# A change to a kernel

A Trainium2 kernel in Tile for eight cores. Each change is traced through the code before it is run; then its result is given, and at the end why.

## The inputs

From the reference program:

~~~python
kernel_name = 'mk_prb_d1_jaxref_r8_336b27'
_drawn_inputs = setup_float32
def setup_float32(seed: int=0):
    np.random.seed(seed)
    _w = jnp.asarray
    def _L0_attn_setup():
        import jax, jax.numpy as jnp
        import numpy as np
        EPS = 1e-06
        def _rmsnorm(x, scale):
            var = jnp.mean(jnp.square(x), axis=-1, keepdims=True)
            return x * jax.lax.rsqrt(var + EPS) * scale
        key = jax.random.key(0)
        ks = jax.random.split(key, 6)
        B, S, D, H, Dh = (2, 256, 128, 16, 64)
        x = jax.random.normal(ks[0], (B, S, D), dtype=jnp.float32)
        norm_scale = jnp.ones((D,), dtype=jnp.float32)
        wq = jax.random.normal(ks[1], (D, H, Dh), dtype=jnp.float32) / np.sqrt(D)
        wk = jax.random.normal(ks[2], (D, H, Dh), dtype=jnp.float32) / np.sqrt(D)
        wv = jax.random.normal(ks[3], (D, H, Dh), dtype=jnp.float32) / np.sqrt(D)
        w_out = jax.random.normal(ks[4], (H, Dh, D), dtype=jnp.float32) / np.sqrt(H * Dh)
        b_out = jnp.zeros((D,), dtype=jnp.float32)
        return {'x': x, 'norm_scale': norm_scale, 'wq': wq, 'wk': wk, 'wv': wv, 'w_out': w_out, 'b_out': b_out}
    _L0_attn_in = _L0_attn_setup()
    def _L0_ffn_setup():
        import jax, jax.numpy as jnp
        import numpy as np
        EMB, HID, E, TOPK = (128, 512, 8, 2)
        key = jax.random.key(0)
        ks = jax.random.split(key, 10)
        s = 0.02
        return {'x': jax.random.normal(ks[0], (4, 256, EMB), jnp.float32), 'rw1': s * jax.random.normal(ks[1], (EMB, HID), jnp.float32), 'rb1': jnp.zeros((HID,), jnp.float32), 'rw2': s * jax.random.normal(ks[2], (HID, E), jnp.float32), 'rb2': jnp.zeros((E,), jnp.float32), 'w1': s * jax.random.normal(ks[3], (E, EMB, HID), jnp.float32), 'b1': jnp.zeros((E, HID), jnp.float32), 'w2': s * jax.random.normal(ks[4], (E, HID, EMB), jnp.float32), 'b2': jnp.zeros((E, EMB), jnp.float32)}
    _L0_ffn_in = _L0_ffn_setup()
    _d = {'L0_attn_x': _L0_attn_in['x'], 'L0_attn_norm_scale': _L0_attn_in['norm_scale'], 'L0_attn_wq': _L0_attn_in['wq'], 'L0_attn_wk': _L0_attn_in['wk'], 'L0_attn_wv': _L0_attn_in['wv'], 'L0_attn_w_out': _L0_attn_in['w_out'], 'L0_attn_b_out': _L0_attn_in['b_out'], 'L0_ffn_rw1': _L0_ffn_in['rw1'], 'L0_ffn_rb1': _L0_ffn_in['rb1'], 'L0_ffn_rw2': _L0_ffn_in['rw2'], 'L0_ffn_rb2': _L0_ffn_in['rb2'], 'L0_ffn_w1': _L0_ffn_in['w1'], 'L0_ffn_b1': _L0_ffn_in['b1'], 'L0_ffn_w2': _L0_ffn_in['w2'], 'L0_ffn_b2': _L0_ffn_in['b2']}
    _x0 = _d['L0_attn_x']
    _d['L0_attn_x'] = jax.random.normal(jax.random.fold_in(jax.random.key(0), 1), (16, 512, 128), dtype=_x0.dtype)
    del _x0
    return _d
def setup_float32(seed=0):
    import zlib
    import numpy as np
    out = dict(_drawn_inputs(seed))
    spreads = {'L0_attn_norm_scale': (1.0, 0.2),
     'L0_attn_b_out': (0.0, 0.1),
     'L0_ffn_rb1': (0.0, 0.277),
     'L0_ffn_rb2': (0.0, 0.1),
     'L0_ffn_b1': (0.0, 0.46),
     'L0_ffn_b2': (0.0, 0.1)}
    factors = {}
    for name, (base, spread) in spreads.items():
        noise = np.random.default_rng([zlib.crc32(name.encode()), seed]).standard_normal(out[name].shape)
        drawn = base * np.exp(spread * noise) if base else spread * noise
        out[name] = jnp.asarray(drawn.astype(out[name].dtype))
    for name, factor in factors.items():
        out[name] = (out[name] * factor).astype(out[name].dtype)
    return out
def setup_inputs():
    return {k: jnp.asarray(v).astype(jnp.bfloat16) for k, v in setup_float32(0).items()}
~~~

## The kernel

This version passes the check below.

~~~python
import numpy as np
import ml_dtypes
from contextlib import ExitStack
import concourse.bass as bass
from concourse import mybir
from concourse.kernels.custom_comms.mesh import tile_mesh_allgather_device
F32 = mybir.dt.float32
BF = mybir.dt.bfloat16
ACT = mybir.ActivationFunctionType
ALU = mybir.AluOpType
ET = mybir.EngineType
GROUP = [list(range(8))]
I32 = mybir.dt.int32
NB = 23
def input_shard_spec():
    return {"L0_attn_x": (("core_a", "core_b", "hbm"), None, None)}
def const_table():
    ident = np.eye(128, dtype=np.float32)
    ones = np.ones((128, 128), np.float32)
    io = np.zeros((128, 8), np.float32)
    io[:] = np.arange(8)
    lower = np.triu(np.ones((128, 128), np.float32), 1)
    kb = np.zeros((128, 24), np.float32)
    kb[:] = 128 * np.arange(24)
    row = np.arange(128, dtype=np.float32)[:, None]
    return np.concatenate([ident, ones, io, lower, kb, row], 1).astype(ml_dtypes.bfloat16)
def kernel(tc, ins, outs):
    nc = tc.nc
    out = outs[0]
    x = ins["L0_attn_x"]
    ct = const_table()
    ctab = nc.inline_tensor(ct, name="ctab")
    with ExitStack() as st:
        cp = st.enter_context(tc.sbuf_pool(name="consts", bufs=1))
        wp = st.enter_context(tc.sbuf_pool(name="work", bufs=2))
        pp = st.enter_context(tc.sbuf_pool(name="probs", bufs=3))
        ps = st.enter_context(tc.psum_pool(name="psS", bufs=2))
        pa = st.enter_context(tc.psum_pool(name="psA", bufs=4))
        dp = st.enter_context(tc.tile_pool(name="dram", bufs=2, space=bass.MemoryType.DRAM))
        dp1 = st.enter_context(tc.tile_pool(name="dram1", bufs=1, space=bass.MemoryType.DRAM))
        def acc(shape=(128, 512), dt=F32):
            return pa.tile(list(shape), dt, tag="acc", name="acc")
        def stile(shape=(128, 2, 512), dt=F32):
            return ps.tile(list(shape), dt, tag="S", name="S")
        V = cp.tile([128, 8, 16, 66], BF, name="V")
        zz = cp.tile([128, 512], BF, name="zz")
        nc.vector.memset(zz[:], 0.0)
        nc.gpsimd.memset(V[:, :, :, 64:65], 1.0)
        warm = cp.tile([128, 1], BF, name="warm")
        nc.scalar.activation(warm[:], zz[:, 0:1], ACT.Silu)
        neghalf = cp.tile([128, 2, 4], F32, name="neghalf")
        nc.gpsimd.memset(neghalf[:], -0.5)
        xs = cp.tile([128, 2, 4, 128], BF, name="xs")
        nc.sync.dma_start(out=xs[:, 0], in_=x[0].rearrange("(p j) d -> p j d", j=4))
        C = cp.tile([128, ct.shape[1]], BF, name="C")
        nc.scalar.dma_start(out=C[:], in_=ctab[:, :])
        nc.sync.dma_start(out=xs[:, 1], in_=x[1].rearrange("(p j) d -> p j d", j=4))
        ident = C[:, 0:128]
        ONE = C[:, 128:160]
        ONES = C[:, 128:256]
        IO8 = C[:, 256:264]
        LOW = C[:, 264:392]
        KB = C[:, 392:392 + NB]
        ROW = C[:, 416:417]
        rw1 = cp.tile([128, 512], BF, name="rw1")
        nc.scalar.dma_start(out=rw1[:], in_=ins["L0_ffn_rw1"][:, :])
        nsc = cp.tile([128, 1], BF, name="nsc")
        nc.sync.dma_start(out=nsc[:], in_=ins["L0_attn_norm_scale"].rearrange("(p o) -> p o", o=1))
        rb1 = cp.tile([128, 4], BF, name="rb1")
        nc.scalar.dma_start(out=rb1[:], in_=ins["L0_ffn_rb1"].rearrange("(c p) -> p c", p=128))
        wq = cp.tile([128, 1024], BF, name="wq")
        wk = cp.tile([128, 1024], BF, name="wk")
        wv = cp.tile([128, 1024], BF, name="wv")
        nc.sync.dma_start(out=wk[:], in_=ins["L0_attn_wk"].rearrange("d h e -> d (h e)"))
        nc.sync.dma_start(out=wq[:], in_=ins["L0_attn_wq"].rearrange("d h e -> d (h e)"))
        nc.sync.dma_start(out=wv[:], in_=ins["L0_attn_wv"].rearrange("d h e -> d (h e)"))
        rw2 = cp.tile([128, 4, 8], BF, name="rw2")
        nc.sync.dma_start(out=rw2[:], in_=ins["L0_ffn_rw2"].rearrange("(c p) e -> p c e", p=128))
        rb2 = cp.tile([128, 8], BF, name="rb2")
        nc.sync.dma_start(out=rb2[:], in_=bass.AP(ins["L0_ffn_rb2"].tensor if hasattr(ins["L0_ffn_rb2"], "tensor") else ins["L0_ffn_rb2"], 0, [[0, 128], [1, 8]]))
        bo = cp.tile([128, 128], BF, name="bo")
        nc.sync.dma_start(out=bo[:], in_=bass.AP(ins["L0_attn_b_out"].tensor if hasattr(ins["L0_attn_b_out"], "tensor") else ins["L0_attn_b_out"], 0, [[0, 128], [1, 128]]))
        wo = cp.tile([128, 8, 128], BF, name="wo")
        nc.sync.dma_start(out=wo[:], in_=ins["L0_attn_w_out"].rearrange("(c h) e d -> (h e) c d", h=2))
        xnT = cp.tile([128, 2, 512], BF, name="xnT")
        hT = cp.tile([128, 2, 512], BF, name="hT")
        xnt = cp.tile([128, 2, 4, 128], BF, name="xnt")
        lnv = {}
        def ln_stats(b):
            mv = wp.tile([128, 4, 2], F32, name="mv")
            bs = wp.tile([128, 4, 6], F32, name="bs")
            for j in range(4):
                nc.vector.bn_stats(bs[:, j], xs[:, b, j])
            for j in range(4):
                nc.vector.bn_aggr(mv[:, j], bs[:, j])
            vv = wp.tile([128, 2, 4], F32, name="vv")
            nc.vector.tensor_scalar(vv[:, 0], mv[:, :, 1], 1.0 + 1e-6, 1e-11, ALU.mult, ALU.add)
            nc.vector.tensor_scalar(vv[:, 1], mv[:, :, 1], 1e-5, None, ALU.add)
            rs = wp.tile([128, 2, 4], F32, name="rs")
            nc.gpsimd.tensor_tensor(rs[:], vv[:], neghalf[:], ALU.pow)
            lnv[b] = mv, rs
        def ln_apply(b):
            mv, rs = lnv[b]
            hh = wp.tile([128, 4, 128], BF, name="hh")
            xn = xnt[:, b]
            nb = wp.tile([128, 2], F32, name="nb")
            nc.vector.scalar_tensor_tensor(nb[:], mv[:, 2:4, 0], -1.0, rs[:, 1, 2:4], ALU.mult, ALU.mult)
            for j in range(2):
                nc.vector.tensor_scalar(xn[:, j], xs[:, b, j], mv[:, j, 0:1], rs[:, 1, j:j + 1], ALU.subtract, ALU.mult)
            def half():
                for j in range(4):
                    nc.vector.tensor_scalar(hh[:, j], xs[:, b, j], mv[:, j, 0:1], rs[:, 0, j:j + 1], ALU.subtract, ALU.mult)
            def rest():
                for j in range(2, 4):
                    nc.scalar.activation(xn[:, j], xs[:, b, j], ACT.Identity, scale=rs[:, 1, j:j + 1], bias=nb[:, j - 2:j - 1])
            return hh, xn, half, rest
        def xpose_in(src, dst, b, ev):
            t = acc((128, 512), BF)
            for j in range(4):
                nc.tensor.transpose(t[:, j * 128:(j + 1) * 128], src[:, j], ident)
            ev(dst[:, b], t[:])
        def ev_copy(o, i):
            nc.vector.tensor_copy(o, i)
        def ev_act(o, i):
            nc.scalar.activation(o, i, ACT.Copy)
        def ev_scale(o, i):
            nc.vector.tensor_scalar(o, i, nsf[:, 0:1], None, ALU.mult)
        rh = {}
        def router_up(b):
            for c2 in range(2):
                t = stile()
                for h in range(2):
                    c = c2 * 2 + h
                    nc.tensor.matmul(t[:, h], rw1[:, c * 128:(c + 1) * 128], xnT[:, b], start=True, stop=True)
                for h in range(2):
                    c = c2 * 2 + h
                    rh[b, c] = wp.tile([128, 512], BF, tag="w1b", name="rh", bufs=NB)
                    nc.scalar.activation(rh[b, c][:], t[:, h], ACT.Silu, bias=rb1f[:, c:c + 1])
        QK = {}
        def proj_1(n, i):
            b, pr = units[n]
            if i == 0:
                QK[n] = wp.tile([128, 2, 512], BF, name="QK", bufs=4)
            t = acc()
            nc.tensor.matmul(t[:], (wk, wq)[i][:, pr * 128:(pr + 1) * 128], hT[:, b], start=True, stop=True)
            nc.vector.tensor_copy(QK[n][:, i], t[:])
        def proj_v(b, j, half):
            t = acc()
            nc.tensor.matmul(t[:], hT[:, b, j * 128:(j + 1) * 128], wv[:, half * 512:(half + 1) * 512], start=True, stop=True)
            nc.vector.tensor_copy(V[:, b * 4 + j, half * 8:(half + 1) * 8, 0:64], t[:].rearrange("p (h e) -> p h e", e=64))
        def scores(n, kc):
            b, pr = units[n]
            S = stile()
            for a in range(2):
                nc.tensor.matmul(S[:, a], QK[n][64 * a:64 * a + 64, 0, kc * 128:kc * 128 + 128],
                                 QK[n][64 * a:64 * a + 64, 1], start=True, stop=True)
            nc.scalar.activation(Pq[n][:, kc], S[:], ACT.Exp, scale=0.125)
        nv = cp.tile([128, 16, 512], BF, name="nv")
        rzall = cp.tile([128, 16, 2, 4], F32, name="rzall")
        nvq = {}
        def pv(n, hf):
            b, pr = units[n]
            P = Pq[n]
            O = acc((128, 2, 2, 65))
            for qt in range(2):
                for a in range(2):
                    q0 = (hf * 2 + qt) * 128
                    for kc in range(4):
                        nc.tensor.matmul(O[:, qt, a], P[:, kc, a, q0:q0 + 128], V[:, b * 4 + kc, 2 * pr + a, 0:65],
                                         start=(kc == 0), stop=(kc == 3))
            if hf == 0:
                nvq[n] = wp.tile([128, 4, 2, 64], BF, name="nvq", bufs=3)
            rz = rzall[:, n, hf].rearrange("p (q a) -> p q a", a=2)
            nc.vector.reciprocal(rz, O[:, :, :, 64])
            nc.vector.tensor_tensor(nvq[n][:, hf * 2:hf * 2 + 2], O[:, :, :, 0:64], rz[:, :, :, None].to_broadcast((128, 2, 2, 64)), ALU.mult)
        def nvt(n):
            t = acc((128, 512), BF)
            for j in range(4):
                nc.tensor.transpose(t[:, j * 128:(j + 1) * 128], nvq[n][:, j].rearrange("p a e -> p (a e)"), ident)
            nc.vector.tensor_copy(nv[:, n], t[:])
        units = [(b, pr) for b in range(2) for pr in range(8)]
        Pq = {}
        res = cp.tile([128, 2, 4, 128], F32, name="res")
        ex = cp.tile([128, 2, 8], F32, name="ex")
        oh = cp.tile([128, 2, 8, 8], BF, name="oh")
        ohp = cp.tile([128, 2, 8, 8], F32, name="ohp")
        cnt = cp.tile([128, 8, 8], BF, name="cnt")
        pos = cp.tile([128, 2, 8], I32, name="pos")
        bei = cp.tile([1, NB], I32, name="bei")
        OHB = cp.tile([128, 24], BF, name="OHB")
        web = cp.tile([128, 128], BF, name="web")
        bb = cp.tile([128, 4, 24], F32, name="bb")
        xT = cp.tile([128, NB, 128], BF, name="xT")
        w1b = {}
        w2b = {}
        weT = cp.tile([128, 128], BF, name="weT")
        nsf = cp.tile([128, 1], F32, name="nsf")
        rb1f = cp.tile([128, 4], F32, name="rb1f")
        def startup():
            ln_stats(0)
            ln_stats(1)
            nc.vector.tensor_copy(nsf[:], nsc[:])
            nc.vector.tensor_copy(rb1f[:], rb1[:])
            wt = acc()
            for _ in range(11):
                nc.tensor.matmul(wt[:], zz[:, 0:128], zz[:], start=True, stop=True)
            hh0, xn0, half0, rest0 = ln_apply(0)
            rest0()
            half0()
            xpose_in(xn0, xnT, 0, ev_act)
            hh1, xn1, half1, rest1 = ln_apply(1)
            rest1()
            xpose_in(hh0, hT, 0, ev_scale)
            half1()
            router_up(0)
            proj_1(0, 0)
            proj_1(0, 1)
            xpose_in(xn1, xnT, 1, ev_copy)
            xpose_in(hh1, hT, 1, ev_scale)
            proj_v(0, 0, 0)
            proj_v(0, 1, 0)
            router_up(1)
            proj_v(0, 2, 0)
            proj_v(0, 3, 0)
            proj_1(1, 0)
            proj_1(1, 1)
        with tc.manual_schedule(engines={ET.PE, ET.Activation, ET.DVE, ET.Pool}):
            startup()
            B1P = cp.tile([128, 512], BF, name="B1P")
            nc.gpsimd.memset(B1P[:], 0.0)
            xg = cp.tile([128, NB, 128], BF, name="xg")
            nc.gpsimd.memset(xg[:], 0.0)
            xbuf = dp1.tile([NB * 128, 128], BF, name="xbuf")
            ybuf = dp1.tile([NB * 128, 128], BF, name="ybuf")
            nc.gpsimd.dma_start(out=xbuf[:, :].rearrange("(p k) d -> p (k d)", p=128), in_=xg[:].rearrange("p k d -> p (k d)"))
            B2X = cp.tile([128, 8, 128], BF, name="B2X")
            nc.gpsimd.memset(B2X[:], 0.0)
            nc.sync.dma_start(out=B1P[0:8, :], in_=ins["L0_ffn_b1"][:, :])
            for t in range(8):
                nc.sync.dma_start(out=B2X[t * 8:(t + 1) * 8, t], in_=ins["L0_ffn_b2"][:, :])
            for b in range(2):
                for j in range(4):
                    nc.gpsimd.tensor_tensor(res[:, b, j], xs[:, b, j], bo[:], ALU.add)
        def router_down():
            t = acc((128, 8, 8))
            for b in range(2):
                for j in range(4):
                    for c in range(4):
                        nc.tensor.matmul(t[:, b * 4 + j], rh[b, c][:, j * 128:(j + 1) * 128], rw2[:, c], start=(c == 0), stop=(c == 3))
            lg = wp.tile([128, 8, 8], F32, name="lg")
            nc.vector.tensor_tensor(lg[:], t[:], rb2[:, None, :].to_broadcast((128, 8, 8)), ALU.add)
            m8 = wp.tile([128, 8, 8], F32, name="m8")
            i8 = wp.tile([128, 8, 8], mybir.dt.uint32, name="i8")
            for k in range(8):
                nc.vector.max(m8[:, k], lg[:, k])
                nc.vector.max_index(i8[:, k], m8[:, k], lg[:, k])
            i8f = wp.tile([128, 8, 2], F32, name="i8f")
            nc.vector.tensor_copy(i8f[:], i8[:, :, 0:2])
            dl = wp.tile([128, 8], F32, name="dl")
            nc.vector.tensor_tensor(dl[:], m8[:, :, 1], m8[:, :, 0], ALU.subtract)
            nc.scalar.activation(ex[:, 1], dl[:], ACT.Exp)
            den = wp.tile([128, 8], F32, name="den")
            nc.vector.tensor_scalar(den[:], ex[:, 1], 1.0, None, ALU.add)
            nc.vector.reciprocal(ex[:, 0], den[:])
            nc.vector.tensor_tensor(ex[:, 1], ex[:, 1], ex[:, 0], ALU.mult)
            for k in range(2):
                nc.vector.tensor_tensor(oh[:, k], IO8[:, None, :].to_broadcast((128, 8, 8)), i8f[:, :, k:k + 1].to_broadcast((128, 8, 8)), ALU.is_equal)
            nc.vector.tensor_tensor(cnt[:], oh[:, 0], oh[:, 1], ALU.add)
        def dispatch():
            pf = acc((128, 2, 8, 8))
            nc.tensor.matmul(pf[:, 0], LOW, cnt[:], start=True, stop=False)
            for s in range(1, 8):
                nc.tensor.matmul(pf[:, 0, s:8], ONES, cnt[:, 0:8 - s], start=False, stop=(s == 7))
            for s in range(8):
                nc.tensor.matmul(pf[:, 1, 0], ONES, cnt[:, s], start=(s == 0), stop=(s == 7))
            ci = wp.tile([128, 8], I32, name="ci")
            nc.vector.tensor_scalar(ci[:], pf[:, 1, 0], 127.0, None, ALU.add)
            nc.vector.tensor_scalar(ci[:], ci[:], -128, None, ALU.bitwise_and)
            inc = wp.tile([128, 8], F32, name="inc")
            onf = wp.tile([128, 8], F32, name="onf")
            nc.vector.memset(onf[:], 1.0)
            nbf = wp.tile([128, 8], F32, name="nbf")
            nc.vector.tensor_copy(nbf[:], ci[:])
            nc.vector.tensor_tensor_scan(inc[:], onf[:], nbf[:], 0.0, ALU.mult, ALU.add)
            sta = wp.tile([128, 8], F32, name="sta")
            nc.vector.tensor_tensor(sta[:], inc[:], nbf[:], ALU.subtract)
            ps_ = wp.tile([128, 8, 8], F32, name="ps_")
            nc.vector.tensor_tensor(ps_[:], pf[:, 0], sta[:, None, :].to_broadcast((128, 8, 8)), ALU.add)
            for k in range(2):
                tm = wp.tile([128, 8, 8], F32, name="tm")
                nc.vector.tensor_tensor(tm[:], ps_[:], oh[:, k], ALU.mult)
                tr = wp.tile([128, 8], F32, name="tr")
                nc.vector.reduce_sum(tr[:], tm[:], axis=mybir.AxisListType.X)
                nc.vector.tensor_copy(pos[:, k], tr[:])
            cm = wp.tile([128, NB, 8], F32, name="cm")
            nc.vector.tensor_tensor(cm[:], inc[:, None, :].to_broadcast((128, NB, 8)), KB[:, :, None].to_broadcast((128, NB, 8)), ALU.is_le)
            bf = wp.tile([128, NB], F32, name="bf")
            nc.vector.reduce_sum(bf[:], cm[:], axis=mybir.AxisListType.X)
            nc.vector.tensor_scalar(bf[:], bf[:], 7.0, None, ALU.min)
            nc.vector.tensor_copy(bei[:], bf[0:1])
            rowf = wp.tile([128, 1], F32, name="rowf")
            nc.vector.tensor_copy(rowf[:], ROW)
            nc.vector.tensor_scalar(OHB[:, 0:NB], bf[:], rowf[:, 0:1], None, ALU.is_equal)
            prev = []
            for t in range(8):
                for k in range(2):
                    i = nc.gpsimd.indirect_dma_start(out=xbuf[:, :], out_offset=bass.IndirectOffsetOnAxis(ap=pos[:, k, t:t + 1], axis=0),
                                                     in_=xnt[:, t // 4, t % 4], in_offset=None)
                    for q in prev:
                        tc.declare_no_dep(i.ins, q, reason="rows of one permutation are disjoint")
                    prev.append(i.ins)
            for k in range(2):
                nc.vector.tensor_tensor(ohp[:, k], oh[:, k], ex[:, k, :, None].to_broadcast((128, 8, 8)), ALU.mult)
            nc.vector.memset(web[:], 0.0)
            nc.vector.tensor_tensor(web[:, 0:64].rearrange("p (t e) -> p t e", e=8), ohp[:, 0], ohp[:, 1], ALU.add)
        def weights(lo, hi):
            for k in range(lo, min(hi, NB)):
                ev = nc.sync.value_load(bei[0:1, k:k + 1], min_val=0, max_val=7)
                w1b[k] = wp.tile([128, 512], BF, tag="w1b", name="w1b", bufs=NB)
                w2b[k] = wp.tile([128, 4, 128], BF, name="w2b", bufs=NB)
                nc.sync.dma_start(out=w1b[k][:], in_=ins["L0_ffn_w1"][bass.ds(ev, 1)].rearrange("o d h -> (o d) h"))
                nc.sync.dma_start(out=w2b[k][:].rearrange("p c d -> p (c d)"), in_=ins["L0_ffn_w2"][bass.ds(ev, 1)].rearrange("o (p c) d -> p (o c) d", c=4))
        def dispatch2():
            tt = acc((128, 128), BF)
            nc.tensor.transpose(tt[:], web[:], ident)
            nc.vector.tensor_copy(weT[:], tt[:])
            t = acc((128, 4, 24))
            for c in range(4):
                nc.tensor.matmul(t[:, c, 0:NB], B1P[:, c:512:4], OHB[:, 0:NB], start=True, stop=True)
            nc.vector.tensor_copy(bb[:, :, 0:NB], t[:, :, 0:NB])
            for g in range(0, NB, 6):
                e = min(NB, g + 6)
                nc.gpsimd.dma_start(out=xg[:, g:e], in_=xbuf[g * 128:e * 128, :].rearrange("(k p) d -> p k d", p=128))
        def xpose(g):
            e = min(NB, g + 4)
            t = acc((128, 4, 128), BF)
            for k in range(g, e):
                nc.tensor.transpose(t[:, k - g], xg[:, k], ident)
            nc.vector.tensor_copy(xT[:, g:e], t[:, 0:e - g])
        def moe_up(k0):
            n = min(2, NB - k0)
            S = stile((128, 2, 4, 128))
            mode = "PDDDPDDPDDPD"[k0 // 2]
            for i in range(n):
                for c in range(4):
                    nc.tensor.matmul(S[:, i, c], w1b[k0 + i][:, c:512:4], xT[:, k0 + i], start=(c == 0), stop=(c == 3 and mode != "P"))
                if mode == "P":
                    for c in range(4):
                        nc.tensor.matmul(S[:, i, c], B1P[:, c:512:4], OHB[:, k0 + i:k0 + i + 1].to_broadcast((128, 128)), start=False, stop=(c == 3))
            fh = wp.tile([128, 2, 4, 128], BF, name="fh", bufs=4)
            if mode == "P":
                nc.scalar.activation(fh[:, 0:n], S[:, 0:n], ACT.Silu)
            elif mode == "A":
                for i in range(n):
                    for c in range(4):
                        nc.scalar.activation(fh[:, i, c], S[:, i, c], ACT.Silu, bias=bb[:, c, k0 + i:k0 + i + 1])
            else:
                pre = wp.tile([128, 2, 4, 128], BF, name="pre")
                nc.vector.tensor_tensor(pre[:, 0:n], S[:, 0:n], bb[:, :, k0:k0 + n].rearrange("p c k -> p k c")[:, :, :, None].to_broadcast((128, n, 4, 128)), ALU.add)
                nc.scalar.activation(fh[:, 0:n], pre[:, 0:n], ACT.Silu)
            return fh
        def moe_down(k0, fh, y):
            for i in range(min(2, NB - k0)):
                o = y[:, (k0 + i) % 4]
                for c in range(4):
                    nc.tensor.matmul(o, fh[:, i, c], w2b[k0 + i][:, c], start=(c == 0), stop=(c == 3))
        def moe():
            with tc.manual_schedule(engines={ET.PE, ET.Activation}):
                fhs = {0: moe_up(0), 2: moe_up(2)}
                y = None
                for k0 in range(0, NB, 2):
                    if k0 % 4 == 0 and k0 + 8 < NB:
                        xpose(k0 + 8)
                    if k0 + 4 < NB:
                        fhs[k0 + 4] = moe_up(k0 + 4)
                    if k0 % 4 == 0:
                        y = acc((128, 4, 128))
                    moe_down(k0, fhs.pop(k0), y)
                    if k0 % 4 == 2 or k0 + 2 >= NB:
                        g = k0 // 4 * 4
                        e = min(NB, g + 4)
                        ysb = wp.tile([128, 4, 128], BF, name="ysb")
                        nc.scalar.activation(ysb[:, 0:e - g], y[:, 0:e - g], ACT.Copy)
                        nc.gpsimd.dma_start(out=ybuf[g * 128:e * 128, :].rearrange("(k p) d -> p k d", p=128), in_=ysb[:, 0:e - g])
            for t in range(8):
                for k in range(2):
                    yg[t, k] = wp.tile([128, 128], BF, name="yg", bufs=16)
                    nc.gpsimd.indirect_dma_start(out=yg[t, k][:], out_offset=None, in_=ybuf[:, :],
                                                 in_offset=bass.IndirectOffsetOnAxis(ap=pos[:, k, t:t + 1], axis=0))
        yg = {}
        def combine(t):
            for k in range(2):
                r = res[:, t // 4, t % 4]
                nc.vector.scalar_tensor_tensor(r, yg[t, k][:], ex[:, k, t:t + 1], r, ALU.mult, ALU.add)
        ot = {}
        def outproj(n):
            b, pr = units[n]
            if pr == 0:
                ot[b] = acc()
            t = ot[b]
            for j in range(4):
                nc.tensor.matmul(t[:, j * 128:(j + 1) * 128], nv[:, n, j * 128:(j + 1) * 128], wo[:, pr],
                                 start=(pr == 0 and j == 0), stop=(pr == 7 and j == 3))
            if pr == 4:
                for j in range(4):
                    nc.tensor.matmul(t[:, j * 128:(j + 1) * 128], weT[:], B2X[:, b * 4 + j], start=False, stop=False)
        def send(b):
            mine = cp.tile([128, 512], BF, name=f"mine{b}")
            nc.vector.tensor_tensor(mine[:], res[:, b].rearrange("p j d -> p (j d)"), ot[b][:], ALU.add)
            every = wp.tile([128, 8, 512], BF, name="every", bufs=1)
            tile_mesh_allgather_device(tc, every[:], mine[:], "R p f -> S p R f", replica_groups=GROUP)
            nc.sync.dma_start(out=out[b:16:2].rearrange("R (p j) d -> p R (j d)", j=4), in_=every[:])
        vjobs = [(0, j, 1) for j in range(4)] + [(1, j, h) for h in range(2) for j in range(4)]
        def pv_tail(n):
            b, pr = units[n]
            P = Pq[n]
            Os = [acc((128, 2, 2, 65)) for _ in range(2)]
            for kc in range(4):
                for hf in range(2):
                    for qt in range(2):
                        for a in range(2):
                            q0 = (hf * 2 + qt) * 128
                            nc.tensor.matmul(Os[hf][:, qt, a], P[:, kc, a, q0:q0 + 128], V[:, b * 4 + kc, 2 * pr + a, 0:65],
                                             start=(kc == 0 and qt == 0 and a == 0), stop=(kc == 3 and qt == 1 and a == 1))
            nvq[n] = wp.tile([128, 4, 2, 64], BF, name="nvq", bufs=3)
            for hf in range(2):
                O = Os[hf]
                rz = rzall[:, n, hf].rearrange("p (q a) -> p q a", a=2)
                nc.vector.reciprocal(rz, O[:, :, :, 64])
                nc.vector.tensor_tensor(nvq[n][:, hf * 2:hf * 2 + 2], O[:, :, :, 0:64], rz[:, :, :, None].to_broadcast((128, 2, 2, 64)), ALU.mult)
        MOE = 8
        for n in range(16):
            if n == MOE:
                moe()
            with tc.manual_schedule(engines={ET.PE, ET.Activation}):
                Pq[n] = pp.tile([128, 4, 2, 512], BF, name="P")
                scores(n, 0)
                if n + 2 < 16:
                    proj_1(n + 2, 0)
                if n >= 2:
                    nvt(n - 2)
                scores(n, 1)
                if n >= 1:
                    pv(n - 1, 0)
                scores(n, 2)
                if n >= 1:
                    pv(n - 1, 1)
                if n == 0:
                    router_down()
                if n == MOE - 1:
                    xpose(0)
                scores(n, 3)
                if n == MOE - 1:
                    xpose(4)
                if n == 1:
                    dispatch()
                if n + 2 < 16:
                    proj_1(n + 2, 1)
                if vjobs and n >= 1:
                    proj_v(*vjobs.pop(0))
                if n == 4:
                    dispatch2()
                if 2 <= n <= 7:
                    weights((n - 2) * 4, (n - 1) * 4)
                for u in {11: (), 12: (8,), 13: (9, 10), 14: (11, 12), 15: (13,)}.get(n, (n - 3,) if n >= 3 else ()):
                    outproj(u)
                for t in {10: (0, 1), 11: (2, 3), 12: (4, 5), 13: (6, 7)}.get(n, ()):
                    combine(t)
                if n == 11:
                    send(0)
                if n == 15:
                    nvt(14)
                    outproj(14)
                    pv_tail(15)
                    nvt(15)
                    outproj(15)
        send(1)
~~~

## The check

Each version is built for the chip and then run in the instruction-level simulator with its race detector on. The run must end, and the outputs must be finite and agree with the reference within bounds. A version can fail by a data race, a semaphore race, a deadlock, NaN or inf, wrong values, a read of memory that it has not written, or a refusal by the build. The simulator fills memory that was never written with NaN and refuses most reads of bytes that still belong to an earlier tile. Tile gives a tile its slot at its first write; tiles of one tag take their slots in the order in which the code first writes them, while other ready work may be reordered; a deadlock over slots is found when the kernel is built.

## Change 1, to the kernel above

~~~diff
--- before.py
+++ after.py
@@ -241,6 +241,20 @@
             for b in range(2):
                 for j in range(4):
                     nc.gpsimd.tensor_tensor(res[:, b, j], xs[:, b, j], bo[:], ALU.add)
+        rt = {}
+        def router_probs():
+            m8 = rt[0]
+            dl = wp.tile([128, 8], F32, name="dl")
+            nc.vector.tensor_tensor(dl[:], m8[:, :, 1], m8[:, :, 0], ALU.subtract)
+            nc.scalar.activation(ex[:, 1], dl[:], ACT.Exp)
+            den = wp.tile([128, 8], F32, name="den")
+            nc.vector.tensor_scalar(den[:], ex[:, 1], 1.0, None, ALU.add)
+            nc.vector.reciprocal(ex[:, 0], den[:])
+            nc.vector.tensor_tensor(ex[:, 1], ex[:, 1], ex[:, 0], ALU.mult)
+            for k in range(2):
+                nc.vector.tensor_tensor(ohp[:, k], oh[:, k], ex[:, k, :, None].to_broadcast((128, 8, 8)), ALU.mult)
+            nc.vector.memset(web[:], 0.0)
+            nc.vector.tensor_tensor(web[:, 0:64].rearrange("p (t e) -> p t e", e=8), ohp[:, 0], ohp[:, 1], ALU.add)
         def router_down():
             t = acc((128, 8, 8))
             for b in range(2):
@@ -249,20 +263,14 @@
                         nc.tensor.matmul(t[:, b * 4 + j], rh[b, c][:, j * 128:(j + 1) * 128], rw2[:, c], start=(c == 0), stop=(c == 3))
             lg = wp.tile([128, 8, 8], F32, name="lg")
             nc.vector.tensor_tensor(lg[:], t[:], rb2[:, None, :].to_broadcast((128, 8, 8)), ALU.add)
-            m8 = wp.tile([128, 8, 8], F32, name="m8")
+            m8 = cp.tile([128, 8, 8], F32, name="m8")
+            rt[0] = m8
             i8 = wp.tile([128, 8, 8], mybir.dt.uint32, name="i8")
             for k in range(8):
                 nc.vector.max(m8[:, k], lg[:, k])
                 nc.vector.max_index(i8[:, k], m8[:, k], lg[:, k])
             i8f = wp.tile([128, 8, 2], F32, name="i8f")
             nc.vector.tensor_copy(i8f[:], i8[:, :, 0:2])
-            dl = wp.tile([128, 8], F32, name="dl")
-            nc.vector.tensor_tensor(dl[:], m8[:, :, 1], m8[:, :, 0], ALU.subtract)
-            nc.scalar.activation(ex[:, 1], dl[:], ACT.Exp)
-            den = wp.tile([128, 8], F32, name="den")
-            nc.vector.tensor_scalar(den[:], ex[:, 1], 1.0, None, ALU.add)
-            nc.vector.reciprocal(ex[:, 0], den[:])
-            nc.vector.tensor_tensor(ex[:, 1], ex[:, 1], ex[:, 0], ALU.mult)
             for k in range(2):
                 nc.vector.tensor_tensor(oh[:, k], IO8[:, None, :].to_broadcast((128, 8, 8)), i8f[:, :, k:k + 1].to_broadcast((128, 8, 8)), ALU.is_equal)
             nc.vector.tensor_tensor(cnt[:], oh[:, 0], oh[:, 1], ALU.add)
@@ -309,10 +317,6 @@
                     for q in prev:
                         tc.declare_no_dep(i.ins, q, reason="rows of one permutation are disjoint")
                     prev.append(i.ins)
-            for k in range(2):
-                nc.vector.tensor_tensor(ohp[:, k], oh[:, k], ex[:, k, :, None].to_broadcast((128, 8, 8)), ALU.mult)
-            nc.vector.memset(web[:], 0.0)
-            nc.vector.tensor_tensor(web[:, 0:64].rearrange("p (t e) -> p t e", e=8), ohp[:, 0], ohp[:, 1], ALU.add)
         def weights(lo, hi):
             for k in range(lo, min(hi, NB)):
                 ev = nc.sync.value_load(bei[0:1, k:k + 1], min_val=0, max_val=7)
@@ -340,7 +344,7 @@
         def moe_up(k0):
             n = min(2, NB - k0)
             S = stile((128, 2, 4, 128))
-            mode = "PDDDPDDPDDPD"[k0 // 2]
+            mode = "DDPDDDPDDDPD"[k0 // 2]
             for i in range(n):
                 for c in range(4):
                     nc.tensor.matmul(S[:, i, c], w1b[k0 + i][:, c:512:4], xT[:, k0 + i], start=(c == 0), stop=(c == 3 and mode != "P"))
@@ -364,34 +368,47 @@
                 o = y[:, (k0 + i) % 4]
                 for c in range(4):
                     nc.tensor.matmul(o, fh[:, i, c], w2b[k0 + i][:, c], start=(c == 0), stop=(c == 3))
-        def moe():
+        def moe(extra, s0, s1):
             with tc.manual_schedule(engines={ET.PE, ET.Activation}):
                 fhs = {0: moe_up(0), 2: moe_up(2)}
-                y = None
-                for k0 in range(0, NB, 2):
+                extra()
+                ys = {}
+                def down(k0):
+                    g = k0 // 4 * 4
+                    if k0 % 4 == 0:
+                        ys[g] = acc((128, 4, 128))
+                    moe_down(k0, fhs.pop(k0), ys[g])
+                    if k0 % 4 == 2 or k0 + 2 >= NB:
+                        e = min(NB, g + 4)
+                        ysb = wp.tile([128, 4, 128], BF, name="ysb")
+                        nc.scalar.activation(ysb[:, 0:e - g], ys[g][:, 0:e - g], ACT.Copy)
+                        nc.gpsimd.dma_start(out=ybuf[g * 128:e * 128, :].rearrange("(k p) d -> p k d", p=128), in_=ysb[:, 0:e - g])
+                xpose(8)
+                for k0 in range(4, NB, 2):
+                    fhs[k0] = moe_up(k0)
                     if k0 % 4 == 0 and k0 + 8 < NB:
                         xpose(k0 + 8)
-                    if k0 + 4 < NB:
-                        fhs[k0 + 4] = moe_up(k0 + 4)
-                    if k0 % 4 == 0:
-                        y = acc((128, 4, 128))
-                    moe_down(k0, fhs.pop(k0), y)
-                    if k0 % 4 == 2 or k0 + 2 >= NB:
-                        g = k0 // 4 * 4
-                        e = min(NB, g + 4)
-                        ysb = wp.tile([128, 4, 128], BF, name="ysb")
-                        nc.scalar.activation(ysb[:, 0:e - g], y[:, 0:e - g], ACT.Copy)
-                        nc.gpsimd.dma_start(out=ybuf[g * 128:e * 128, :].rearrange("(k p) d -> p k d", p=128), in_=ysb[:, 0:e - g])
+                    if k0 + 2 < NB:
+                        down(k0 - 4)
+                s0()
+                for k0 in (NB // 2 * 2 - 4, NB // 2 * 2 - 2):
+                    down(k0)
+                s1()
+                down(NB // 2 * 2)
             for t in range(8):
                 for k in range(2):
                     yg[t, k] = wp.tile([128, 128], BF, name="yg", bufs=16)
                     nc.gpsimd.indirect_dma_start(out=yg[t, k][:], out_offset=None, in_=ybuf[:, :],
                                                  in_offset=bass.IndirectOffsetOnAxis(ap=pos[:, k, t:t + 1], axis=0))
+                if t >= 2:
+                    combine(t - 2)
+            combine(6)
+            combine(7)
         yg = {}
         def combine(t):
             for k in range(2):
                 r = res[:, t // 4, t % 4]
-                nc.vector.scalar_tensor_tensor(r, yg[t, k][:], ex[:, k, t:t + 1], r, ALU.mult, ALU.add)
+                nc.gpsimd.scalar_tensor_tensor(r, yg[t, k][:], ex[:, k, t:t + 1], r, ALU.mult, ALU.add)
         ot = {}
         def outproj(n):
             b, pr = units[n]
@@ -430,16 +447,18 @@
                 nc.vector.tensor_tensor(nvq[n][:, hf * 2:hf * 2 + 2], O[:, :, :, 0:64], rz[:, :, :, None].to_broadcast((128, 2, 2, 64)), ALU.mult)
         MOE = 8
         for n in range(16):
+            Pq[n] = pp.tile([128, 4, 2, 512], BF, name="P")
             if n == MOE:
-                moe()
+                moe(late, lambda: scores(MOE, 0), lambda: scores(MOE, 1))
             with tc.manual_schedule(engines={ET.PE, ET.Activation}):
-                Pq[n] = pp.tile([128, 4, 2, 512], BF, name="P")
-                scores(n, 0)
+                if n != MOE:
+                    scores(n, 0)
                 if n + 2 < 16:
                     proj_1(n + 2, 0)
                 if n >= 2:
                     nvt(n - 2)
-                scores(n, 1)
+                if n != MOE:
+                    scores(n, 1)
                 if n >= 1:
                     pv(n - 1, 0)
                 scores(n, 2)
@@ -454,18 +473,21 @@
                     xpose(4)
                 if n == 1:
                     dispatch()
-                if n + 2 < 16:
-                    proj_1(n + 2, 1)
-                if vjobs and n >= 1:
-                    proj_v(*vjobs.pop(0))
+                def late(n=n):
+                    if n + 2 < 16:
+                        proj_1(n + 2, 1)
+                    if vjobs and n >= 1:
+                        proj_v(*vjobs.pop(0))
+                    for u in {11: (), 12: (8,), 13: (9, 10), 14: (11, 12), 15: (13,)}.get(n, (n - 3,) if n >= 3 else ()):
+                        outproj(u)
+                if n != MOE - 1:
+                    late()
+                if n == 2:
+                    router_probs()
                 if n == 4:
                     dispatch2()
                 if 2 <= n <= 7:
                     weights((n - 2) * 4, (n - 1) * 4)
-                for u in {11: (), 12: (8,), 13: (9, 10), 14: (11, 12), 15: (13,)}.get(n, (n - 3,) if n >= 3 else ()):
-                    outproj(u)
-                for t in {10: (0, 1), 11: (2, 3), 12: (4, 5), 13: (6, 7)}.get(n, ()):
-                    combine(t)
                 if n == 11:
                     send(0)
                 if n == 15:
~~~

### Trace

1. The hunks in order.
   - New `router_probs` holds the lines for `dl`, `ex`, `den`, `ohp` and `web`, and reads `rt[0]`.
   - `m8` moves from `wp` to `cp`.
   - The probability lines leave `router_down`, and the `ohp`/`web` lines leave `dispatch`.
   - The mode string becomes `"DDPDDDPDDDPD"`.
   - `moe(extra, s0, s1)` gets a new order of up, transpose and down, and dictionary `ys` (tag `acc`).
   - The gathers are interleaved with `combine`, and `combine` moves from DVE to Pool.
   - `Pq[n]` is created earlier, and scores 0 and 1 of unit 8 move into `moe`.
   - `late` takes `proj_1(n + 2, 1)`, `proj_v` and `outproj`; for n=7 it runs inside `moe`.
   - `router_probs` runs at n=2, and the combines at n=10 to 13 go.

2. Who writes `m8`, `oh` and `ex` before the moved reads? `router_down` at n=0 executes `rt[0] = m8`, and eight `nc.vector.max(m8[:, k], lg[:, k])` fill all of `m8`. `oh` is written at n=0. `router_probs` at n=2 reads both, writes `ex[:, 1]`, then `ex[:, 0]`, then the product, then both halves of `ohp`, then `web`. The first reader of `web` is the transpose in `dispatch2` at n=4. `ex` is otherwise read only in `combine`, inside `moe` at n=8. `m8` is one tile in a bufs=1 pool with a single allocation. Every byte has its writer first.

3. Does `dispatch` at n=1 need anything removed? It reads `cnt` and `oh`, both still from `router_down`; `pos`, `bei` and `OHB` do not depend on `ex`. The Exp on ScalarE is traced at n=2 after `late()`; it waits for a DVE subtract whose input comes from n=0, so no ring forms through the fixed ACT order.

4. Does the closure hand over the right unit? At n=7, `def late(n=n)` binds 7 and `if n != MOE - 1` skips the call. At n=8, `moe(late, ...)` is evaluated before the new `def`, so `extra()` is unit 7's work: `proj_1(9, 1)`, the seventh V job `(1, 2, 0)`, and `outproj(4)`. Then n=8 pops `(1, 3, 0)` in its own `late`. Unit 8's first `pv` comes at n=9, after all four `(1, j, 0)` jobs. `QK[9]` half 1 is ready before `scores(9, 0)`. Order is kept.

5. `outproj` relative to `dispatch2`: `if pr == 4` reads `weT` and `B2X` first at unit 4, now inside `moe`, with `weT` from n=4. The n=4 call is `outproj(1)`, which does not read `weT`. Accumulation into `ot[0]` still runs 0, 1, 2, 3, 4, then 5 at n=8, 6 at n=9, 7 at n=10, and `send(0)` at n=11. The start flag remains on unit 0, j=0, so one first matmul clears the bank, as the Trainium skill's PSUM page requires for regions of one bank that share one clearing matmul. This holds.

6. The `moe` loop by hand, NB=23. Before it: up 0, up 2, `extra`, `xpose(8)`. xT blocks 0–7 came at n=7.
   - k0=4: up 4, `xpose(12)`, down 0 creates `ys[0]`.
   - k0=6: up 6, down 2 finishes `ys[0]`, copy, store of rows 0–511.
   - k0=8: up 8 reads blocks 8 and 9, `xpose(16)`, down 4.
   - k0=12: up 12, `xpose(20)` since 20 < 23, down 8.
   - k0=20: up 20 with blocks from `xpose(20)`, down 16 creates `ys[16]`.
   - k0=22: up 22 with n=1; 24 < 23 is false, so no down.
   After it: `s0`, down 18 (finishes g=16), down 20 (creates `ys[20]`), `s1`, down 22 (g=20, e=23).
   All twelve downs run once; ybuf rows 0–2943 are all stored.

7. Can slots ring up? `fh` has bufs=4; the live set peaks at three, for example 18, 20, 22 at the end. `S` has two slots: when up 22 is issued, up 18's S has its reader earlier in the stream; `s0` then needs up 20's slot, read by a Silu before it in ACT order (k0=20 is index 10, "P"). `s1` needs up 22's slot, freed by the DVE add of mode "D", which waits on `pre`, freed by earlier Silus. `acc` has four: `ot[0]` holds one, `ys` one, leaving two for `xpose`, `proj_1` and `proj_v`, each evacuated by DVE. No later instruction is needed to free an earlier one.

8. P slots: unit 8 takes the third-previous buffer, unit 5's, whose readers `pv(5, ·)` sit at n=6. `Pq[8]` is first written in `s0`, after unit 7's scores at n=7, so the tag order stands. `QK[8]` came whole at n=6. Kcs 2 and 3 follow at n=8, and `pv(8, ·)` reads at n=9.

9. Modes: twelve characters, index 0 to 11. Index 11 is "D" with n=1, and `pre[:, 0:1]` and `bb[:, :, 22:23]` agree. In "P" the bias matmul adds with start=False; in "D" the stop falls at c=3 and DVE adds `bb`, written at n=4. Each i is one bank of 4×128 fp32, cleared once at c=0. The values are the same in either mode.

10. Is `nc.gpsimd.scalar_tensor_tensor` legal? Operands: `yg` bf16 SBUF, scalar `ex[:, k, t:t+1]` fp32 SBUF, `res` fp32 SBUF in and out. None is PSUM, which the Trainium skill's GPSIMD page forbids to that engine. The Trainium skill does not say whether this particular opcode runs there, so some doubt over the build remains. The two combines of one t read and write the same partitions of `res`, so the skill's warning about other cores' partitions does not apply here, and Tile adds the wait between them.

11. Combine order: at t=2 `combine(0)` reads `yg[0, 0]` and `yg[0, 1]`, traced two trips earlier; t=7 handles 5; then 6 and 7 follow. Each t is combined once, before `send(0)` and `send(1)`. The `yg` tag has 16 slots for 16 tiles. `combine` and `yg` are bound before the call at n=8. Pool waits on gathers, which wait on ybuf stores traced earlier, so no cycle arises. `send` reads `res` through tracked tiles.

12. Forecast: no certain fault is found. The riskiest new access is the Pool combine into `res`; its SBUF operands and Tile's waits on the tracked `res` close the data side, leaving only the opcode's acceptance open. The closure for unit 7 is closed by `def late(n=n)`. The version is expected to pass.

Verdict before the run: it passes the check (chance of passing: 83 in 100).

### Result

The version was refused by the build.

~~~text
ValueError: I-1744: Engine Pool is invalid for TensorScalarPtr instruction. Must be DVE. A scalar_tensor_tensor runs only on the Vector engine (DVE), and the compiler refuses the program. Use nc.vector.scalar_tensor_tensor
~~~

## Trying a fix

Step 10 left this open, and I-1744 decides it: `nc.gpsimd.scalar_tensor_tensor` in `combine` is a TensorScalarPtr instruction, invalid on Pool, required on DVE. The repair can supply DVE there; splitting it on Pool would add temporaries. No other Pool line uses that opcode, and the new gather order stays in place.

~~~diff
--- before.py
+++ after.py
@@ -409,5 +409,5 @@
             for k in range(2):
                 r = res[:, t // 4, t % 4]
-                nc.gpsimd.scalar_tensor_tensor(r, yg[t, k][:], ex[:, k, t:t + 1], r, ALU.mult, ALU.add)
+                nc.vector.scalar_tensor_tensor(r, yg[t, k][:], ex[:, k, t:t + 1], r, ALU.mult, ALU.add)
         ot = {}
         def outproj(n):
~~~

The passing kernel issued this very instruction on DVE with the same operands, so the refusal goes. The 16 combines now enter the DVE stream near the gathers, but DVE is outside the manual schedule there, and each waits only on earlier stores and gathers, with 16 `yg` slots. A fault in the reordered `moe` that the refusal hid is the remaining risk, and it looks small. Chance of passing: 88 in 100.

The patched version passed the check.

The run confirms that the build accepts `combine` on `nc.vector` and that the reordered `moe` passes the check; the patched version was not run on a chip. The patch cures the fault and gives up the move of `combine` to Pool. "would add temporaries" is not forced: a product written back into `yg` needs none, though it rounds to bf16. "each waits only on earlier stores and gathers" omits the writers of `ex` and `res`.

## Why change 1 failed

The deciding rule is about the engine: this opcode has one legal engine, whatever its operands, its order or its space. The rule comes from the build's message; the Trainium skill's GPSIMD page bars Pool from PSUM, which does not decide an instruction whose operands all lie in SBUF. Before the change the same line in `combine` stood on `nc.vector`, as the call in `ln_apply` still does.

On a chip. The build refuses this version, so no program exists and nothing reaches a chip.

The trace in hindsight. Step 10 reached the right line and left it with "some doubt over the build remains". It checked memory and partitions, which do not decide whether Pool takes this opcode, and step 12 reduced the point to "only the opcode's acceptance open" beside an 83 percent chance of passing.

The printed code offered a hint, not a proof: in the original every `scalar_tensor_tensor`, in `ln_apply` and in `combine`, stands on `nc.vector`, while Pool's arithmetic there is `tensor_tensor`. No printed line supported the first use of this opcode on Pool.

The counts that bear on the reordered `moe` hold in steps 6, 7 and 9: twelve downs, ybuf rows 0 to 2943, three live `fh` tiles, and index 10 of the mode string being "P". The patched version keeps that order and passed, so the refusal hid no fault of that order that the check finds. One sentence of step 9 is false: "The values are the same in either mode". Mode "D" rounds the biased sum to bf16 in `pre` before the Silu, while mode "P" gives the Silu the fp32 sum in PSUM, so the values can differ by that rounding. The patched version stayed within the bounds with the new mode string.

To carry over. When a change moves an instruction from DVE to Pool, check that Pool accepts that exact opcode before weighing operands or order; a `scalar_tensor_tensor` must stay on `nc.vector`.
